# A change to a kernel

A Trainium2 kernel in raw Bass. Each change is traced through the code before it is run; then its result is given, and at the end why.

## The inputs

The reference program's inputs, by name, type and shape:

~~~text
x: float32 [16, 128, 128]
ctx_2048: float32 [16, 128, 256]
mask_S_fk1: float32 [128]
mask_S_fk0: float32 [128]
L0_xattn_Wq: float32 [128, 1024]
L0_xattn_Wk: float32 [256, 1024]
L0_xattn_Wv: float32 [256, 1024]
L0_xattn_Wo: float32 [1024, 128]
L0_xattn_bo: float32 [128]
L0_xattn_token_indices_A: int32 [2]
L0_xattn_token_indices_B: int32 [2]
L1_xattn_Wq: float32 [128, 1024]
L1_xattn_Wk: float32 [256, 1024]
L1_xattn_Wv: float32 [256, 1024]
L1_xattn_Wo: float32 [1024, 128]
L1_xattn_bo: float32 [128]
L1_xattn_token_indices_A: int32 [2]
L1_xattn_token_indices_B: int32 [2]
L2_xattn_wq: float32 [128, 128]
L2_xattn_wk: float32 [256, 32]
L2_xattn_wv: float32 [256, 32]
L2_xattn_wo: float32 [128, 128]
L2_xattn_norm_w: float32 [128]
L3_xattn_Wq: float32 [128, 1024]
L3_xattn_Wk: float32 [256, 1024]
L3_xattn_Wv: float32 [256, 1024]
L3_xattn_Wo: float32 [1024, 128]
L3_xattn_bo: float32 [128]
L3_xattn_token_indices_A: int32 [2]
L3_xattn_token_indices_B: int32 [2]
~~~

## The kernel

This version passes the check below. Parts that the changes do not touch are left out, as marked.

~~~python
from contextlib import ExitStack
import concourse.bass as bass
from concourse import mybir
F32 = mybir.dt.float32
F32R = mybir.dt.float32r
ALU = mybir.AluOpType
ACT = mybir.ActivationFunctionType
AX = mybir.AxisListType
P = 128
B, T, C = 16, 128, 128
CT, KT = 256, 2
HEADS, HD = 16, 64
INNER = HEADS * HD
PAIRS = HEADS // 2
KV, RD = 4, 8
REP = HEADS // KV
GB = 2
G = B // GB
GT = GB * T
SLOTS = 8
SUPPRESS = 20.0
EPS = 1e-5
FAR = 3.4e38
CHUNK = 3 * 256
WV0 = 4 * CHUNK
WCOLS = WV0 + KT * INNER
WIDE = 3
NARROW_AT = 2 * G
LAST_AT = 3 * G
def build_program(nc, x, ctx_in, masks, tokens, wq, wk, wv, wo, bo, nwq, nwk, nwv, nwo, nw, out):
    with ExitStack() as stack:
        def sb(name, shape, dt=F32):
            return stack.enter_context(nc.sbuf_tensor(name, shape, dt))
        def sem(name):
            return stack.enter_context(nc.semaphore(name))
# ... lines 36 to 45 left out
        v_sb = sb("v_sb", [P, GB, INNER])
# ... lines 47 to 53 left out
        mean_w = sb("mean_w", [P, 1])
        alpha = sb("alpha", [P, T], F32R)
        sel = sb("sel", [P, WIDE, T], F32R)
        bias = sb("bias", [P, WIDE, T])
        bo_sb = sb("bo_sb", [P, WIDE])
        nw_sb = sb("nw_sb", [P, 1])
        eps_sb = sb("eps_sb", [P, 1])
        nw_h, nw_l = sb("nw_h", [P, 8, P], F32R), sb("nw_l", [P, 8, P], F32R)
        nwo_h, nwo_l = sb("nwo_h", [P, REP, C], F32R), sb("nwo_l", [P, REP, C], F32R)
        sq = sb("sq", [P, B * T])
        last_x = sb("last_x", [P, GT])
        result_sb = sq
        root = sb("root", [P, B])
# ... lines 67 to 84 left out
        NK = KV * GT
        NK_AT = [0, 2 * GT * PAIRS - NK]
        nk_h, nk_l = ([k[:, at:at + NK].rearrange("p (g t) -> p g t", g=KV) for at in NK_AT]
                      for k in (k_hf, k_lf))
        nq_h, nq_l = ([q[:, e * REP * GT:(e + 1) * REP * GT].rearrange("p (r t) -> p r t", r=REP)
                       for e in range(2)] for q in (q_hf, q_lf))
        nv = [v_sb[:, e, 0:GB * P].rearrange("p (b n) -> p b n", b=GB) for e in range(2)]
        def bank(name):
            return stack.enter_context(nc.psum_tensor(name, [P, 512], F32))
        ps_s = [bank("ps_s0"), bank("ps_s1")]
        ps_t = bank("ps_t")
        ps_o = bank("ps_o")
        ps_k = bank("ps_k")
        ps_q = bank("ps_q")
        ps_v = bank("ps_v")
# ... lines 100 to 110 left out
        k_ready, k_hi, k_lo = sem("k_ready"), sem("k_hi"), sem("k_lo")
        q_ready, q_hi, q_lo = sem("q_ready"), sem("q_hi"), sem("q_lo")
        v_ready, v_copied = sem("v_ready"), sem("v_copied")
        nk_ready, nk_hi, nk_lo = sem("nk_ready"), sem("nk_hi"), sem("nk_lo")
        nq_ready, nq_hi, nq_lo = sem("nq_ready"), sem("nq_hi"), sem("nq_lo")
        nv_ready, nv_copied = sem("nv_ready"), sem("nv_copied")
# ... lines 117 to 134 left out
        sq_ready, mean_ready, root_ready = sem("sq_ready"), sem("mean_ready"), sem("root_ready")
        inv_ready, peak_ready = sem("inv_ready"), sem("peak_ready")
        fin_t, fin_copied, stored = sem("fin_t"), sem("fin_copied"), sem("stored")
        def wait(eng, semaphore, value):
            if not isinstance(value, int) or value > 0:
                eng.wait_ge(semaphore, value)
        PIECES = {"wide": {0: [("k", 2, 0)], 1: [("v", 0, 0), ("q", 2, 0)], 2: [("k", 3, 0)],
                           3: [("v", 1, 0), ("q", 3, 0)], 4: [("k", 0, 1)], 5: [("v", 2, 0), ("q", 0, 1)],
                           6: [("k", 1, 1)], 7: [("q", 1, 1), ("v", 3, 0)]},
                  "narrow": {2: [("nv", 0, 0)], 4: [("nk", 0, 1)], 5: [("nq", 0, 1)], 7: [("nq", 1, 1)]}}
        FIRST_PIECES = [("k", 0), ("q", 0), ("k", 1), ("q", 1)]
        TLAG, PLAG, OLAG = 2, 3, 4
        XS_AT = 4
        UPDATE_AT = 5
        REFRESH = {0: 0, 3: 1, 5: 2, 6: 3, 7: 4}
        REFRESH_5 = 3
        REFRESH_WO = {1: 0, 3: 1, 5: 2, 7: 3}
        EARLY = 2 * (G - 2)
        MEAN_AT = 6
        def pieces(u, cur, nxt):
            found = []
            for kind, mine, ahead in (("wide", cur == "wide", nxt == "wide"),
                                      ("narrow", cur == "narrow", nxt == "narrow")):
                found += [p for p in PIECES[kind].get(u, ()) if (ahead if p[2] else mine)]
            return found
        def chunk(t, c):
            if c < 4:
                return t[:, c * CHUNK:(c + 1) * CHUNK]
            n = KT * INNER // 2
            return t[:, WV0 + (c - 4) * n:WV0 + (c - 3) * n]
        def o_bank(kind, step_of_slot, u):
            turns = kind == "narrow" and not (isinstance(step_of_slot, int) and step_of_slot == LAST_AT - 1)
            return ps_k if turns and u % 2 else ps_o
        def nk_bank(g):
            return ps_k if isinstance(g, int) and g == 0 else ps_v
        def raw(layer, c):
            if layer == 0 and c == 2:
                return probsT[:, :, :, :].rearrange("p r h t -> p (r h t)")[:, 0:CHUNK]
            turn = (c + (c > 2)) % 2 if layer == 0 else c % 2
            return w_raw[:, turn, 0:CHUNK if c < 4 else KT * INNER // 2]
        def raw_free(layer, c):
            if layer == 0:
                return {3: 1, 4: 2, 5: 4}.get(c, 0)
            return 6 * layer + max(c - 1, 0)
        def step_cols(g):
            return bass.ds(g * GT, GT)
        def walk(eng, step):
            w, n = "wide", "narrow"
            step(0, 0, 0, 0, None, w, w)
            with eng.Fori(1, G - 2) as s:
                step(s, s, s, 0, w, w, w)
            step(G - 2, G - 2, G - 2, 0, w, w, w)
            step(G - 1, G - 1, G - 1, 0, w, w, w)
            step(G, G, 0, 1, w, w, w)
            with eng.Fori(G + 1, 2 * G - 1) as s:
                step(s, s, s - G, 1, w, w, w)
            step(2 * G - 1, 2 * G - 1, G - 1, 1, w, w, n)
            step(NARROW_AT, 2 * G, 0, None, w, n, n)
            step(NARROW_AT + 1, 2 * G, 1, None, n, n, n)
            with eng.Fori(1, G // 2 - 1) as i:
                for e in range(2):
                    step(2 * i + (NARROW_AT + e), 2 * G, 2 * i + e, None, n, n, n, e)
            step(LAST_AT - 2, 2 * G, G - 2, None, n, n, n)
            step(LAST_AT - 1, 2 * G, G - 1, None, n, n, w)
            step(LAST_AT, 2 * G, 0, 2, n, w, w)
            with eng.Fori(1, G - 1) as g:
                step(g + LAST_AT, g + 2 * G, g, 2, w, w, w)
            step(4 * G - 1, 3 * G - 1, G - 1, 2, w, w, None)
        block = stack.enter_context(nc.Block())
        @block.sync
        def _(sp):
            def load_chunk(layer, c):
                wait(sp, w_hi, raw_free(layer, c))
                wait(sp, w_lo, raw_free(layer, c))
                dst = raw(layer, c)
                if c < 4:
                    cols = slice(256 * c, 256 * c + 256)
                    dst = dst.rearrange("p (m n) -> p m n", m=3)
                    sp.dma_start(dst[:, 0:KT, :],
                                 wk[layer].rearrange("(k p) n -> p k n", p=P)[:, :, cols]).then_inc(w_loaded[c], 16)
                    sp.dma_start(dst[:, KT, :], wq[layer, :, cols]).then_inc(w_loaded[c], 16)
                else:
                    sp.dma_start(dst.rearrange("p (k n) -> p k n", k=KT),
                                 wv[layer].rearrange("(k p) n -> p k n", p=P)[:, :, 512 * (c - 4):512 * (c - 3)])\
                      .then_inc(w_loaded[c], 16)
            def load_wo(layer, part):
                wait(sp, wo_hi, 4 * layer + part - 1)
                wait(sp, wo_lo, 4 * layer + part - 1)
                sp.dma_start(wo_raw[:, part % 2, :, :],
                             wo[layer, 256 * part:256 * part + 256].rearrange("(a p) n -> p a n", p=P))\
                  .then_inc(wo_loaded[part], 16)
            def load_cv(g, b, after):
                if after is not None:
                    wait(sp, after[0], after[1])
                for dst, src in ((cv_h, c_h), (cv_l, c_l)):
                    sp.dma_start(dst[:, b, :, :].bitcast(F32), src[:, :, bass.ds(g * GT + b * T, T)].bitcast(F32))\
                      .then_inc(cv_loaded[b], 16)
            def refresh(layer):
                s = G * layer + G - 1
                sp.wait_ge(q_ready, 4 * s + 1)
                sp.wait_ge(k_ready, 4 * s + 1)
                load_chunk(layer + 1, 0)
                for b in range(GB):
                    load_cv(G - 1, b, (v_ready, 4 * s - 1 + b))
                sp.wait_ge(q_ready, 4 * s + 2)
                sp.wait_ge(k_ready, 4 * s + 2)
                load_chunk(layer + 1, 1)
                sp.wait_ge(q_ready, 4 * s + 3)
                sp.wait_ge(k_ready, 4 * s + 3)
                load_chunk(layer + 1, 2)
                sp.wait_ge(q_ready, 4 * s + 4)
                sp.wait_ge(k_ready, 4 * s + 4)
                load_chunk(layer + 1, 3)
                sp.wait_ge(v_ready, 4 * s + 2)
                load_chunk(layer + 1, 4)
                load_cv(0, 0, (v_ready, 4 * s + 3))
                sp.wait_ge(y_ready, 4 * s + 1)
                load_wo(layer + 1, 0)
                load_cv(0, 1, (v_ready, 4 * s + 4))
                load_chunk(layer + 1, 5)
                for part in range(1, 4):
                    sp.wait_ge(y_ready, 4 * s + part + 1)
                    load_wo(layer + 1, part)
            for h in range(2):
                sp.dma_start(ctx_raw[h].rearrange("p (b c) -> p b c", c=CT),
                             ctx_in[8 * h:8 * h + 8].rearrange("b t c -> t b c")).then_inc(ctx_loaded[h], 16)
# ... lines 261 to 308 left out
            def store(g):
                wait(sp, fin_copied, g + 1)
                sp.dma_start(out[bass.ds(g * GB, GB)].rearrange("b t c -> t b c"),
                             result_sb[:, step_cols(g)].rearrange("p (b c) -> p b c", b=GB)).then_inc(stored, 16)
# ... lines 313 to 333 left out
            def clear(ap):
                cleared[0] += 1
                pool.memset(ap.bitcast(F32), 0.0).then_inc(k_cleared, 1)
                pool.wait_ge(k_cleared, cleared[0])
# ... lines 338 to 347 left out
            def squares(t, g):
                wait(pool, x_updated, t)
                xg = xT[:, step_cols(g)]
                pool.tensor_tensor(sq[:, step_cols(g)], xg, xg, ALU.mult).then_inc(sq_ready, 1)
            def clear_parity(t, e, after):
                wait(pool, scores_ready, 8 * t + after)
                for k in (k_hf, k_lf):
                    clear(k[:, NK_AT[e]:NK_AT[e] + NK])
# ... lines 356 to 378 left out
        def _(pe):
            def three(out_ap, lhs, rhs, first, last):
                (a_h, a_l), (b_h, b_l) = lhs, rhs
                pe.matmul(out_ap, a_h, b_l, start=first, stop=False, skip_group_check=True)
                pe.matmul(out_ap, a_l, b_h, start=False, stop=False, skip_group_check=True)
                return pe.matmul(out_ap, a_h, b_h, start=False, stop=last, skip_group_check=True)
# ... lines 385 to 407 left out
            def weights_wait(chunks):
                pe.wait_ge(w_hi, chunks)
                pe.wait_ge(w_lo, chunks)
# ... lines 411 to 430 left out
            def v_piece(t, s, i):
                b, half = i % 2, i // 2
                wait(pe, v_copied, 4 * s + i)
                wait(pe, cv_loaded[b], 32 * (t + 1))
                for k in range(KT):
                    at = WV0 + half * KT * 512 + k * 512
                    mm = three(ps_v[:, :], (cv_h[:, b, k, :], cv_l[:, b, k, :]),
                               (w_h[:, at:at + 512], w_l[:, at:at + 512]), k == 0, k == KT - 1)
                mm.then_inc(v_ready, 1)
            def nk_piece(g):
                wait(pe, nk_hi, g)
                wait(pe, nk_lo, g)
                dst = nk_bank(g)[:, 0:GT]
                for k in range(KT):
                    mm = three(dst, (nw_h[:, 4 + k, :], nw_l[:, 4 + k, :]),
                               (c_h[:, k, step_cols(g)], c_l[:, k, step_cols(g)]), k == 0, k == KT - 1)
                mm.then_inc(nk_ready, 1)
            def nq_piece(t, g, half):
                wait(pe, nq_hi, 2 * g + half)
                wait(pe, nq_lo, 2 * g + half)
                wait(pe, xs_hi, t + 1)
                wait(pe, xs_lo, t + 1)
                for i in range(2):
                    r = 2 * half + i
                    mm = three(ps_q[:, i * GT:(i + 1) * GT], (nw_h[:, r, :], nw_l[:, r, :]),
                               (xs_h[:, :], xs_l[:, :]), True, True)
                mm.then_inc(nq_ready, 1)
            def nv_piece(t, g):
                wait(pe, nv_copied, g)
                for b in range(GB):
                    wait(pe, cv_loaded[b], 32 * (t + 1))
                    for k in range(KT):
                        mm = three(ps_v[:, b * P:(b + 1) * P], (cv_h[:, b, k, :], cv_l[:, b, k, :]),
                                   (nw_h[:, 6 + k, :], nw_l[:, 6 + k, :]), k == 0, k == KT - 1)
                mm.then_inc(nv_ready, 1)
            def scores_wide(n, s, u):
                jj, b = u // 2, u % 2
# ... lines 468 to 471 left out
                for p in range(2):
                    pair, tok = 2 * jj + p, slice(b * T, (b + 1) * T)
                    mm = three(ps_s[u % 2][:, p * 2 * T:(p + 1) * 2 * T].rearrange("p (h t) -> p h t", h=2),
                               (q_h[:, pair, tok], q_l[:, pair, tok]),
                               (k_h[:, pair, :, tok], k_l[:, pair, :, tok]), True, True)
                mm.then_inc(scores_ready, 1)
            def scores_narrow(n, g, e, u):
                r, b = u // 2, u % 2
                wait(pe, exp_done, n - 1)
                if u == 0:
                    wait(pe, nk_hi, g + 1)
                    wait(pe, nk_lo, g + 1)
                if u in (0, 4):
                    wait(pe, nq_hi, 2 * g + u // 4 + 1)
                    wait(pe, nq_lo, 2 * g + u // 4 + 1)
                tok = slice(b * T, (b + 1) * T)
                three(ps_s[u % 2][:, :].rearrange("p (h t) -> p h t", h=4),
                      (nq_h[e][:, r, tok], nq_l[e][:, r, tok]),
                      (nk_h[e][:, :, tok], nk_l[e][:, :, tok]), True, True).then_inc(scores_ready, 1)
            def transposes(n, u):
                wait(pe, norm_done, n + 1)
                wait(pe, pt_copied, n)
                for h in range(4):
                    mm = pe.transpose(ps_t[:, h * T:(h + 1) * T], probs[:, u % 4, h, :], ident[:, :])
                mm.then_inc(pt_ready, 1)
            def weigh(n, t, u, kind, e, v_count):
                wait(pe, pt_copied, n + 1)
                bk = o_bank(kind, t, u)
                turns = kind == "narrow" and not (isinstance(t, int) and (t == LAST_AT - 1 or
                                                                          t == NARROW_AT and u == 0))
                wait(pe, o_hi, n - turns)
                wait(pe, o_lo, n - turns)
                if kind == "narrow" and isinstance(t, int) and t == NARROW_AT and u == 1:
                    pe.wait_ge(root_ready, 1)
                wait(pe, v_copied if kind == "wide" else nv_copied, v_count)
                jj, b = u // 2, u % 2
                for h in range(4):
                    if kind == "wide":
                        a, p = h % 2, h // 2
                        at = (4 * jj + h) * HD
                        mm = pe.matmul(bk[a * HD:(a + 1) * HD, p * T:(p + 1) * T], v_sb[:, b, at:at + HD],
                                       probsT[:, u % 2, h, :], start=True, stop=True)
                    else:
                        mm = pe.matmul(bk[32 * h:32 * h + 32, 0:T], nv[e][:, b, 32 * h:32 * h + 32],
                                       probsT[:, u % 2, h, :], start=True, stop=True)
                mm.then_inc(o_ready, 1)
            def y_piece(t, jj, kind, n_wo):
                wait(pe, o_hi, 8 * t + 2 * jj + 2)
                wait(pe, o_lo, 8 * t + 2 * jj + 2)
                if jj == 0:
                    wait(pe, x_updated, t)
                if kind == "wide":
                    pe.wait_ge(wo_hi, n_wo)
                    pe.wait_ge(wo_lo, n_wo)
                    for a in range(2):
                        mm = three(ps_y[:, 0:GT], (wo_h[:, 2 * jj + a, :], wo_l[:, 2 * jj + a, :]),
                                   (o_h[:, jj % 2, a, :], o_l[:, jj % 2, a, :]), jj + a == 0, jj + a == 4)
                else:
                    mm = three(ps_y[:, 0:GT], (nwo_h[:, jj, :], nwo_l[:, jj, :]),
                               (o_h[:, jj % 2, 0, :], o_l[:, jj % 2, 0, :]), jj == 0, jj == 3)
                mm.then_inc(y_ready, 1)
            def means(bk, first, last):
                pe.wait_ge(sq_ready, (last + 1) // GB)
                for b in range(first, last):
                    mm = pe.matmul(bk[:, b:b + 1], sq[:, b * T:(b + 1) * T], mean_w[:, :], start=True, stop=True)
                mm.then_inc(mean_ready, 1)
            def result(g):
                wait(pe, x_updated, g + (LAST_AT + 1))
                for b in range(GB):
                    mm = pe.transpose(ps_v[:, b * P:(b + 1) * P], last_x[:, b * T:(b + 1) * T], ident[:, :])
                mm.then_inc(fin_t, 1)
            def step(t, s, g, layer, prv, cur, nxt, e=None):
                first = isinstance(s, int) and isinstance(g, int) and g == 0
# ... lines 545 to 549 left out
                for u in range(SLOTS):
# ... lines 551 to 557 left out
                    for what, i, ahead in pieces(u, cur, nxt):
# ... lines 559 to 567 left out
                        elif what == "q":
# ... lines 569 to 572 left out
                            if cur == "narrow" and i == 0:
                                pe.wait_ge(nq_hi, 2 * G)
                                pe.wait_ge(nq_lo, 2 * G)
                            q_piece(t + ahead, s_next if ahead else s, i)
                        elif what == "v":
                            if first:
                                weights_wait(6 * layer + 5 + i // 2)
                            if i == 0 and prv == "narrow":
                                pe.wait_ge(nv_copied, G)
                            if i == 3 and layer == 2 and not first:
                                wait(pe, fin_copied, g)
                            v_piece(t, s, i)
                        elif what == "nk":
                            if cur == "wide":
                                pe.wait_ge(k_hi, 8 * G)
                                pe.wait_ge(k_lo, 8 * G)
                                pe.wait_ge(nw_hi, 2)
                                pe.wait_ge(nw_lo, 2)
                            else:
                                wait(pe, nv_copied, g + 1)
                            nk_piece(g_next)
                        elif what == "nq":
                            if cur == "wide" and i == 0:
                                pe.wait_ge(q_hi, 8 * G)
                                pe.wait_ge(q_lo, 8 * G)
                            nq_piece(t + 1, g_next, i)
                        elif what == "nv":
                            if first:
                                pe.wait_ge(v_copied, 8 * G)
                            elif not isinstance(t, int) or t > NARROW_AT + 1:
                                pe.wait_ge(root_ready, 2)
                            nv_piece(t, g)
                    if u == MEAN_AT and isinstance(t, int) and t == NARROW_AT - 1:
                        pe.wait_ge(nk_hi, 1)
                        pe.wait_ge(nk_lo, 1)
                        means(ps_k, 0, EARLY)
                    if u == MEAN_AT and isinstance(t, int) and t == NARROW_AT + 1:
                        pe.wait_ge(nk_hi, 3)
                        pe.wait_ge(nk_lo, 3)
                        means(ps_v, EARLY, B)
                    if u % 2 == 0 and (u == 6 or prv):
                        jj = (u // 2 + 1) % 4
                        if u == 6:
                            y_piece(t, 0, cur, None if layer is None else 4 * layer + 1 if first
                                    else 4 * layer + 4)
                        else:
                            y_piece(t - 1, jj, prv, 4 * (layer + 1) if layer is not None and not first
                                    else 4 * layer if layer is not None and prv == "wide" else 8)
                    if not (prv is None and u < PLAG):
# ... lines 622 to 624 left out
                            count = 4 * s + (2 * (m // 4) + m % 2 + 1 if m >= 0 else 0)
                        else:
                            count = g + 1 if m >= 0 else (G if cur == "wide" else g)
                        weigh(n - PLAG, t if m >= 0 else t - 1, m % 8, kind, e if m >= 0 else (1 if cur == "wide" else 1 - (e or 0)),
                              count)
                    if layer == 2 and u == UPDATE_AT + 1 and not first:
                        wait(pe, v_copied, 4 * s + 3)
                        result(g - 1)
            pe.wait_ge(setup_hi, 12)
            pe.wait_ge(setup_lo, 8)
            for what, i in FIRST_PIECES:
                weights_wait(i + 1)
                if what == "k":
                    k_piece(0, 0, i)
                else:
                    q_piece(0, 0, i)
            pe.wait_ge(k_cleared, 4)
            pe.wait_ge(bias_ready, 1)
            walk(pe, step)
            t = 4 * G
            for m in (2, 1):
                transposes(8 * t - m, 8 - m)
                if m == 2:
                    y_piece(t - 1, 1, "wide", 12)
                weigh(8 * t - m - 1, t - 1, 7 - m, "wide", None, 12 * G)
            weigh(8 * t - 1, t - 1, 7, "wide", None, 12 * G)
            y_piece(t - 1, 2, "wide", 12)
            y_piece(t - 1, 3, "wide", 12)
            pe.wait_ge(fin_copied, G - 1)
            result(G - 1)
        @block.scalar
        def _(act):
# ... lines 657 to 665 left out
            def split(layer, c):
                act.wait_ge(w_loaded[c], (32 if c < 4 else 16) * (layer + 1))
                act.activation(chunk(w_h, c), raw(layer, c), ACT.Copy).then_inc(w_hi, 1)
            def split_wo(layer, part):
                act.wait_ge(wo_loaded[part], 16 * (layer + 1))
                a = slice(2 * part, 2 * part + 2)
                act.activation(wo_h[:, a, :], wo_raw[:, part % 2, :, :], ACT.Copy).then_inc(wo_hi, 1)
            def split_narrow():
                act.wait_ge(columns_loaded, 16 * 2)
                act.wait_ge(narrow_loaded, 16 * (REP * 5 + 4))
                act.activation(nw_h[:, :, :], nw_raw, ACT.Copy).then_inc(nw_hi, 1)
                act.activation(nwo_h[:, :, :], nwo_raw, ACT.Copy).then_inc(nw_hi, 1)
            def split_x(g, kind, after, used):
                wait(act, x_updated, after)
                if used is not None:
                    wait(act, used[0], used[1])
                if kind == "wide":
                    act.activation(xs_h[:, :], xT[:, step_cols(g)], ACT.Copy).then_inc(xs_hi, 1)
                else:
                    act.activation(xs_h[:, :], xT[:, step_cols(g)], ACT.Identity, scale=nw_sb[:, 0:1])\
                       .then_inc(xs_hi, 1)
            def k_upper(s, jj):
                wait(act, k_ready, 4 * s + jj + 1)
                src = ps_k[:, :].rearrange("p (a t) -> p a t", a=2)
                for half in range(2):
                    rows = slice(64 * half, 64 * half + 64)
                    last = act.activation(k_h[rows, 2 * jj:2 * jj + 2, half, :], src[rows], ACT.Copy)
                last.then_inc(k_hi, 1)
            def q_upper(s, jj):
                wait(act, q_ready, 4 * s + jj + 1)
                act.activation(q_h[:, 2 * jj:2 * jj + 2, :], ps_q[:, :].rearrange("p (a t) -> p a t", a=2),
                               ACT.Copy, scale=-HD ** -0.5).then_inc(q_hi, 1)
            def v_copy(s, i):
                wait(act, v_ready, 4 * s + i + 1)
                act.activation(v_sb[:, i % 2, 512 * (i // 2):512 * (i // 2) + 512], ps_v[:, :], ACT.Copy)\
                   .then_inc(v_copied, 1)
            def nk_upper(g, e):
                wait(act, nk_ready, g + 1)
                for h in range(KV):
                    rows = slice(32 * h, 32 * h + 32)
                    last = act.activation(nk_h[e][rows, h, :], nk_bank(g)[rows, 0:GT], ACT.Copy)
                last.then_inc(nk_hi, 1)
            def nq_upper(g, e, half):
                wait(act, nq_ready, 2 * g + half + 1)
                act.activation(nq_h[e][:, 2 * half:2 * half + 2, :],
                               ps_q[:, :].rearrange("p (a t) -> p a t", a=2), ACT.Copy,
                               scale=RD ** -0.5).then_inc(nq_hi, 1)
            def nv_copy(g, e):
                wait(act, nv_ready, g + 1)
                act.activation(nv[e], ps_v[:, 0:GB * P].rearrange("p (b n) -> p b n", b=GB), ACT.Copy)\
                   .then_inc(nv_copied, 1)
            def roots(bk, first, last, count):
                act.wait_ge(mean_ready, count)
                act.activation(root[:, first:last], bk[:, first:last], ACT.Sqrt, bias=eps_sb[:, :])\
                   .then_inc(root_ready, 1)
            def result_copy(g):
                wait(act, fin_t, g + 1)
                act.activation(result_sb[:, step_cols(g)], ps_v[:, 0:GB * C], ACT.Copy).then_inc(fin_copied, 1)
            def exps(n, u, kind, e):
                wait(act, max_ready, n + 1)
                wait(act, pt_ready, n - 3)
                scale = -1.0 if kind == "wide" else inv[:, e, u % 2:u % 2 + 1]
                for h in range(4):
                    last = act.activation(probs[:, u % 4, h, :], ps_s[u % 2][:, h * T:(h + 1) * T], ACT.Exp,
                                          scale=scale, bias=nmax[:, u % 4, h:h + 1],
                                          accum_out=den[:, u % 4, h:h + 1])
                last.then_inc(exp_done, 1)
            def o_upper(t, n, m, kind):
                wait(act, o_ready, n + 1)
                wait(act, y_ready, 4 * t + m // 2 - 1)
                jj, b = m % 8 // 2, m % 2
                src = o_bank(kind, t if m >= 0 else t - 1, m % 8)
                if kind == "wide":
                    act.activation(o_h[:, jj % 2, :, b * T:(b + 1) * T],
                                   src[:, 0:2 * T].rearrange("p (a t) -> p a t", a=2), ACT.Copy)\
                       .then_inc(o_hi, 1)
                else:
                    act.activation(o_h[:, jj % 2, 0, b * T:(b + 1) * T], src[:, 0:T], ACT.Copy)\
                       .then_inc(o_hi, 1)
            def upper(s, s_next, g_next, e_next, g, e, found, clears):
                for what, i, ahead in found:
                    if what in clears and i == clears[what][0]:
                        act.wait_ge(k_cleared, clears[what][1])
                    if what == "k":
                        k_upper(s_next if ahead else s, i)
                    elif what == "q":
                        q_upper(s_next if ahead else s, i)
                    elif what == "v":
                        v_copy(s, i)
                    elif what == "nk":
                        nk_upper(g_next, e_next)
                    elif what == "nq":
                        nq_upper(g_next, e_next, i)
                    elif what == "nv":
                        nv_copy(g, e)
            def step(t, s, g, layer, prv, cur, nxt, e=None):
                last = isinstance(g, int) and g == G - 1
                known = isinstance(t, int)
                if e is None:
                    e = g % 2 if cur == "narrow" else 1
                s_next = s + (cur == "wide")
                g_next = 0 if last else g + 1
                e_next = 0 if cur == "wide" else 1 - e
                clears = {NARROW_AT - 1: {"nk": (0, 6)}, NARROW_AT: {"nk": (0, 8)}, LAST_AT - 1: {"k": (0, 10)},
                          LAST_AT: {"k": (3, 12)}}.get(t, {}) if known else {}
                for u in range(SLOTS):
                    n, m = 8 * t + u, u - OLAG
                    if not (prv is None and m < 0):
                        o_upper(t, n - OLAG, m, cur if m >= 0 else prv)
                    if layer == 2 and u == UPDATE_AT + 2 and not (known and g == 0):
                        result_copy(g - 1)
                    if u:
                        upper(s, s_next, g_next, e_next, g, e, pieces(u - 1, cur, nxt), clears)
                    elif prv:
                        upper(s - 1, s, g, e, g, e, pieces(7, prv, cur), {})
                    if known and t in (G - 1, NARROW_AT - 1) and u in REFRESH:
                        split(layer + 1, REFRESH[u])
                    if known and t == 0:
                        if u == 0:
                            for c in range(3, 5):
                                split(0, c)
                        if u == REFRESH_5:
                            split(0, 5)
                        if u in REFRESH_WO:
                            split_wo(0, REFRESH_WO[u])
                        if u == SLOTS - 1:
                            split_narrow()
                    if known and t in (G, NARROW_AT):
                        if u == REFRESH_5:
                            split(t // G, 5)
                        if u in REFRESH_WO:
                            split_wo(t // G, REFRESH_WO[u])
                    if u == XS_AT and nxt:
                        if cur == "wide":
                            used = (q_ready, 4 * s + 4)
                        else:
                            used = (nq_ready, 2 * g + 2)
                        split_x(g_next, nxt, 0 if layer == 0 and not last else t - 6, used)
                    if u == MEAN_AT + 1 and known and t == NARROW_AT - 1:
                        roots(ps_k, 0, EARLY, 1)
                    if u == MEAN_AT + 1 and known and t == NARROW_AT + 1:
                        roots(ps_v, EARLY, B, 2)
                    exps(n, u, cur, e)
            act.wait_ge(setup_hi, 12)
            for c in range(3):
                split(0, c)
                if c == 0:
                    split_x(0, "wide", 0, None)
                if c == 1:
                    for what, i in FIRST_PIECES:
                        (k_upper if what == "k" else q_upper)(0, i)
            walk(act, step)
            v_copy(3 * G - 1, 3)
            for m in range(OLAG, 0, -1):
                o_upper(4 * G, 32 * G - m, -m, "wide")
            result_copy(G - 1)
        @block.vector
        def _(dve):
            done = [0]
            def then(ins):
                done[0] += 1
                ins.then_inc(rows_step, 1)
                dve.wait_ge(rows_step, done[0])
# ... lines 829 to 861 left out
            def split(layer, c):
                dve.wait_ge(w_hi, 6 * layer + c + 1)
                dve.tensor_tensor(chunk(w_l, c), raw(layer, c), chunk(w_h, c).bitcast(F32),
                                  ALU.subtract).then_inc(w_lo, 1)
# ... lines 866 to 875 left out
            def split_x(t, g, kind):
                wait(dve, xs_hi, t + 1)
                if kind == "wide":
                    dve.tensor_tensor(xs_l[:, :], xT[:, step_cols(g)], xs_h[:, :].bitcast(F32), ALU.subtract)\
                       .then_inc(xs_lo, 1)
                else:
                    dve.scalar_tensor_tensor(out=xs_l[:, :], in0=xT[:, step_cols(g)], scalar=nw_sb[:, 0:1],
                                             in1=xs_h[:, :].bitcast(F32), op0=ALU.mult, op1=ALU.subtract)\
                       .then_inc(xs_lo, 1)
# ... lines 885 to 912 left out
            def update_x(t, g, layer):
                wait(dve, y_ready, 4 * t + 4)
                xg = xT[:, step_cols(g)]
                if layer is None:
                    dve.tensor_tensor(xg, ps_y[:, 0:GT], xg, ALU.add).then_inc(x_updated, 1)
                else:
                    dve.scalar_tensor_tensor(out=xg if layer < 2 else last_x[:, :], in0=ps_y[:, 0:GT],
                                             scalar=bo_sb[:, layer:layer + 1], in1=xg, op0=ALU.add,
                                             op1=ALU.add).then_inc(x_updated, 1)
# ... lines 922 to 929 left out
            def maxima(n, u):
                wait(dve, scores_ready, n + 1)
                dve.tensor_reduce(peak[:, u % 4, :], ps_s[u % 2][:, :].rearrange("p (h t) -> p h t", h=4),
                                  AX.X, ALU.max, negate=True).then_inc(peak_ready, 1)
            def scale_maxima(g, u, e):
                wait(dve, peak_ready, 8 * g + u + 1)
                dve.tensor_scalar(nmax[:, u % 4, :], peak[:, u % 4, :], inv[:, e, u % 2:u % 2 + 1], None,
                                  ALU.mult).then_inc(max_ready, 1)
            def sums(n, u):
                wait(dve, exp_done, n + 1)
                dve.reciprocal(rden[:, u % 4, :], den[:, u % 4, :]).then_inc(rden_ready, 1)
            def pt_copy(n, u):
                wait(dve, pt_ready, n + 1)
                wait(dve, o_ready, n - 1)
                dve.tensor_copy(probsT[:, u % 2, :, :], ps_t[:, :].rearrange("p (h t) -> p h t", h=4))\
                   .then_inc(pt_copied, 1)
            def o_lower(t, n, m, kind):
                wait(dve, o_hi, n + 1)
                jj, b = m % 8 // 2, m % 2
                src = o_bank(kind, t if m >= 0 else t - 1, m % 8)
                tok = slice(b * T, (b + 1) * T)
                if kind == "wide":
                    dve.tensor_tensor(o_l[:, jj % 2, :, tok], src[:, 0:2 * T].rearrange("p (a t) -> p a t", a=2),
                                      o_h[:, jj % 2, :, tok].bitcast(F32), ALU.subtract).then_inc(o_lo, 1)
                else:
                    dve.tensor_tensor(o_l[:, jj % 2, 0, tok], src[:, 0:T],
                                      o_h[:, jj % 2, 0, tok].bitcast(F32), ALU.subtract).then_inc(o_lo, 1)
# ... lines 957 to 966 left out
            def step(t, s, g, layer, prv, cur, nxt, e=None):
                first = isinstance(g, int) and g == 0
                last = isinstance(g, int) and g == G - 1
                known = isinstance(t, int)
                if e is None:
                    e = g % 2 if cur == "narrow" else 1
                s_next = s + (cur == "wide")
                g_next = 0 if last else g + 1
                e_next = 0 if cur == "wide" else 1 - e
                for u in range(SLOTS):
                    n = 8 * t + u
                    if cur == "wide":
                        if not (prv is None and u < 1):
                            sums(n - 1, (u - 1) % 8)
                        minima(n, u, layer)
                    else:
                        if u == 0:
                            dve.wait_ge(root_ready, 2 if not known or g >= EARLY // GB else 1)
                            dve.reciprocal(inv[:, e, :], root[:, bass.ds(g * GB, GB)]).then_inc(inv_ready, 1)
                        maxima(n, u)
                        sums(n - 1, (u - 1) % 8)
                        if u == 0:
                            wait(dve, inv_ready, g + 1)
                        scale_maxima(g, u, e)
                    m = u - OLAG
                    if not (prv is None and m < 0):
                        o_lower(t, n - OLAG, m, cur if m >= 0 else prv)
                    if not (prv is None and u < TLAG):
                        pt_copy(n - TLAG, (u - TLAG) % 8)
                    if u == UPDATE_AT and prv:
                        update_x(t - 1, G - 1 if first else g - 1,
                                 (layer if not first else layer - 1) if layer is not None and prv == "wide"
                                 else 1 if prv == "wide" else None)
                    if u:
                        lower(s, s_next, g_next, e_next, pieces(u - 1, cur, nxt))
                    elif prv:
                        lower(s - 1, s, g, e, pieces(7, prv, cur))
                    if known and t in (G - 1, NARROW_AT - 1) and u in REFRESH:
                        split(layer + 1, REFRESH[u])
                    if known and t == 0:
                        if u == 0:
                            for c in range(3, 5):
                                split(0, c)
                        if u == REFRESH_5:
                            split(0, 5)
                        if u in REFRESH_WO:
                            split_wo(0, REFRESH_WO[u])
                        if u == SLOTS - 1:
                            split_narrow()
                    if known and t in (G, NARROW_AT):
                        if u == REFRESH_5:
                            split(t // G, 5)
                        if u in REFRESH_WO:
                            split_wo(t // G, REFRESH_WO[u])
                    if u == XS_AT and nxt:
                        split_x(t + 1, g_next, nxt)
# ... lines 1023 to 1029 left out
                if c == 1:
                    for what, i in FIRST_PIECES:
                        (k_lower if what == "k" else q_lower)(0, i)
            dve.wait_ge(columns_loaded, 16 * 2)
            walk(dve, step)
            sums(32 * G - 1, 7)
            o_lower(4 * G, 32 * G - 4, -4, "wide")
            pt_copy(32 * G - 2, 6)
            o_lower(4 * G, 32 * G - 3, -3, "wide")
            pt_copy(32 * G - 1, 7)
            for m in (-2, -1):
                o_lower(4 * G, 32 * G + m, m, "wide")
            update_x(4 * G - 1, G - 1, 2)
def kernel(**inputs):
    import numpy as _np
    import concourse.bacc as _bacc
    from concourse import mybir as _mybir
    from concourse.bass_utils import run_bass_kernel_spmd as _run
    a = {k: _np.asarray(v) for k, v in inputs.items()}
    wide = ("L0", "L1", "L3")
    def stacked(name):
        return _np.stack([a[f"{w}_xattn_{name}"] for w in wide])
    arrays = {
        "x": a["x"], "ctx_in": a["ctx_2048"], "masks": _np.stack([a["mask_S_fk1"], a["mask_S_fk0"]]),
        "tokens": _np.stack([stacked("token_indices_A"), stacked("token_indices_B")], axis=1),
        "wq": stacked("Wq"), "wk": stacked("Wk"), "wv": stacked("Wv"), "wo": stacked("Wo"), "bo": stacked("bo").T,
        "nwq": a["L2_xattn_wq"], "nwk": a["L2_xattn_wk"], "nwv": a["L2_xattn_wv"], "nwo": a["L2_xattn_wo"],
        "nw": a["L2_xattn_norm_w"][:, None],
    }
    arrays = {f"in_{k}": _np.ascontiguousarray(v) for k, v in arrays.items()}
    nc = _bacc.Bacc("TRN2", target_bir_lowering=False, num_devices=1)
    args = [nc.dram_tensor(k, v.shape, _mybir.dt.from_np(v.dtype), kind="ExternalInput").ap()
            for k, v in arrays.items()]
    args.append(nc.dram_tensor("out_x", (B, T, C), _mybir.dt.float32, kind="ExternalOutput").ap())
    build_program(nc, *args)
    r = _run(nc, [arrays], core_ids=[0])
    return r.results[0]["out_x"]
~~~

## The check

Each version is built for the chip and then run in the instruction-level simulator with its race detector on. The run must end, and the outputs must be finite and agree with the reference within bounds. A version can fail by a data race, a semaphore race, a deadlock, NaN or inf, wrong values, a read of memory that it has not written, or a refusal by the build. The simulator fills memory that was never written with NaN and refuses most reads of bytes that still belong to an earlier tile.

## Change 1, to the kernel above

~~~diff
--- before.py
+++ after.py
@@ -138,19 +138,19 @@
         def wait(eng, semaphore, value):
             if not isinstance(value, int) or value > 0:
                 eng.wait_ge(semaphore, value)
-        PIECES = {"wide": {0: [("k", 2, 0)], 1: [("v", 0, 0), ("q", 2, 0)], 2: [("k", 3, 0)],
-                           3: [("v", 1, 0), ("q", 3, 0)], 4: [("k", 0, 1)], 5: [("v", 2, 0), ("q", 0, 1)],
-                           6: [("k", 1, 1)], 7: [("q", 1, 1), ("v", 3, 0)]},
-                  "narrow": {2: [("nv", 0, 0)], 4: [("nk", 0, 1)], 5: [("nq", 0, 1)], 7: [("nq", 1, 1)]}}
+        PIECES = {"wide": {0: [("v", 0, 0), ("q", 2, 0)], 1: [("k", 2, 0)], 2: [("v", 1, 0), ("q", 3, 0)],
+                           3: [("k", 3, 0)], 4: [("v", 2, 0), ("q", 0, 1)], 5: [("k", 0, 1)],
+                           6: [("v", 3, 0), ("q", 1, 1)], 7: [("k", 1, 1)]},
+                  "narrow": {2: [("nv", 0, 0)], 5: [("nk", 0, 1), ("nq", 0, 1)], 7: [("nq", 1, 1)]}}
         FIRST_PIECES = [("k", 0), ("q", 0), ("k", 1), ("q", 1)]
-        TLAG, PLAG, OLAG = 2, 3, 4
-        XS_AT = 4
-        UPDATE_AT = 5
+        TLAG, PLAG, OLAG = 3, 4, 5
+        XS_AT = 3
+        UPDATE_AT = 6
         REFRESH = {0: 0, 3: 1, 5: 2, 6: 3, 7: 4}
-        REFRESH_5 = 3
-        REFRESH_WO = {1: 0, 3: 1, 5: 2, 7: 3}
+        REFRESH_5 = 2
+        REFRESH_WO = {2: 0, 4: 1, 6: 2, 7: 3}
         EARLY = 2 * (G - 2)
-        MEAN_AT = 6
+        MEAN_AT = 4
         def pieces(u, cur, nxt):
             found = []
             for kind, mine, ahead in (("wide", cur == "wide", nxt == "wide"),
@@ -197,7 +197,8 @@
             step(LAST_AT - 2, 2 * G, G - 2, None, n, n, n)
             step(LAST_AT - 1, 2 * G, G - 1, None, n, n, w)
             step(LAST_AT, 2 * G, 0, 2, n, w, w)
-            with eng.Fori(1, G - 1) as g:
+            step(LAST_AT + 1, 2 * G + 1, 1, 2, w, w, w)
+            with eng.Fori(2, G - 1) as g:
                 step(g + LAST_AT, g + 2 * G, g, 2, w, w, w)
             step(4 * G - 1, 3 * G - 1, G - 1, 2, w, w, None)
         block = stack.enter_context(nc.Block())
@@ -231,27 +232,21 @@
                       .then_inc(cv_loaded[b], 16)
             def refresh(layer):
                 s = G * layer + G - 1
-                sp.wait_ge(q_ready, 4 * s + 1)
-                sp.wait_ge(k_ready, 4 * s + 1)
-                load_chunk(layer + 1, 0)
-                for b in range(GB):
-                    load_cv(G - 1, b, (v_ready, 4 * s - 1 + b))
-                sp.wait_ge(q_ready, 4 * s + 2)
-                sp.wait_ge(k_ready, 4 * s + 2)
-                load_chunk(layer + 1, 1)
-                sp.wait_ge(q_ready, 4 * s + 3)
-                sp.wait_ge(k_ready, 4 * s + 3)
-                load_chunk(layer + 1, 2)
-                sp.wait_ge(q_ready, 4 * s + 4)
-                sp.wait_ge(k_ready, 4 * s + 4)
-                load_chunk(layer + 1, 3)
-                sp.wait_ge(v_ready, 4 * s + 2)
+                def chunk_of_pairs(c):
+                    sp.wait_ge(q_ready, 4 * s + c + 1)
+                    sp.wait_ge(k_ready, 4 * s + c + 1)
+                    load_chunk(layer + 1, c)
+                load_cv(G - 1, 0, (v_ready, 4 * s - 1))
+                chunk_of_pairs(0)
+                load_cv(G - 1, 1, (v_ready, 4 * s))
+                for c in range(1, 4):
+                    chunk_of_pairs(c)
+                load_cv(0, 0, (v_ready, 4 * s + 3))
                 load_chunk(layer + 1, 4)
-                load_cv(0, 0, (v_ready, 4 * s + 3))
+                load_cv(0, 1, (v_ready, 4 * s + 4))
+                load_chunk(layer + 1, 5)
                 sp.wait_ge(y_ready, 4 * s + 1)
                 load_wo(layer + 1, 0)
-                load_cv(0, 1, (v_ready, 4 * s + 4))
-                load_chunk(layer + 1, 5)
                 for part in range(1, 4):
                     sp.wait_ge(y_ready, 4 * s + part + 1)
                     load_wo(layer + 1, part)
@@ -501,8 +496,6 @@
                                                                           t == NARROW_AT and u == 0))
                 wait(pe, o_hi, n - turns)
                 wait(pe, o_lo, n - turns)
-                if kind == "narrow" and isinstance(t, int) and t == NARROW_AT and u == 1:
-                    pe.wait_ge(root_ready, 1)
                 wait(pe, v_copied if kind == "wide" else nv_copied, v_count)
                 jj, b = u // 2, u % 2
                 for h in range(4):
@@ -530,10 +523,10 @@
                     mm = three(ps_y[:, 0:GT], (nwo_h[:, jj, :], nwo_l[:, jj, :]),
                                (o_h[:, jj % 2, 0, :], o_l[:, jj % 2, 0, :]), jj == 0, jj == 3)
                 mm.then_inc(y_ready, 1)
-            def means(bk, first, last):
+            def means(first, last):
                 pe.wait_ge(sq_ready, (last + 1) // GB)
                 for b in range(first, last):
-                    mm = pe.matmul(bk[:, b:b + 1], sq[:, b * T:(b + 1) * T], mean_w[:, :], start=True, stop=True)
+                    mm = pe.matmul(ps_q[:, b:b + 1], sq[:, b * T:(b + 1) * T], mean_w[:, :], start=True, stop=True)
                 mm.then_inc(mean_ready, 1)
             def result(g):
                 wait(pe, x_updated, g + (LAST_AT + 1))
@@ -579,8 +572,8 @@
                                 weights_wait(6 * layer + 5 + i // 2)
                             if i == 0 and prv == "narrow":
                                 pe.wait_ge(nv_copied, G)
-                            if i == 3 and layer == 2 and not first:
-                                wait(pe, fin_copied, g)
+                            if i == 0 and layer == 2 and not (isinstance(g, int) and g < 2):
+                                wait(pe, fin_copied, g - 1)
                             v_piece(t, s, i)
                         elif what == "nk":
                             if cur == "wide":
@@ -592,27 +585,24 @@
                                 wait(pe, nv_copied, g + 1)
                             nk_piece(g_next)
                         elif what == "nq":
-                            if cur == "wide" and i == 0:
-                                pe.wait_ge(q_hi, 8 * G)
-                                pe.wait_ge(q_lo, 8 * G)
+                            if i == 0 and isinstance(t, int) and t in (NARROW_AT - 1, NARROW_AT + 1):
+                                pe.wait_ge(root_ready, 1 if t < NARROW_AT else 2)
                             nq_piece(t + 1, g_next, i)
                         elif what == "nv":
                             if first:
                                 pe.wait_ge(v_copied, 8 * G)
-                            elif not isinstance(t, int) or t > NARROW_AT + 1:
-                                pe.wait_ge(root_ready, 2)
                             nv_piece(t, g)
                     if u == MEAN_AT and isinstance(t, int) and t == NARROW_AT - 1:
-                        pe.wait_ge(nk_hi, 1)
-                        pe.wait_ge(nk_lo, 1)
-                        means(ps_k, 0, EARLY)
+                        pe.wait_ge(q_hi, 8 * G)
+                        pe.wait_ge(q_lo, 8 * G)
+                        means(0, EARLY)
                     if u == MEAN_AT and isinstance(t, int) and t == NARROW_AT + 1:
-                        pe.wait_ge(nk_hi, 3)
-                        pe.wait_ge(nk_lo, 3)
-                        means(ps_v, EARLY, B)
-                    if u % 2 == 0 and (u == 6 or prv):
+                        pe.wait_ge(nq_hi, 4)
+                        pe.wait_ge(nq_lo, 4)
+                        means(EARLY, B)
+                    if u % 2 and (u == 7 or prv):
                         jj = (u // 2 + 1) % 4
-                        if u == 6:
+                        if u == 7:
                             y_piece(t, 0, cur, None if layer is None else 4 * layer + 1 if first
                                     else 4 * layer + 4)
                         else:
@@ -628,7 +618,7 @@
                         weigh(n - PLAG, t if m >= 0 else t - 1, m % 8, kind, e if m >= 0 else (1 if cur == "wide" else 1 - (e or 0)),
                               count)
                     if layer == 2 and u == UPDATE_AT + 1 and not first:
-                        wait(pe, v_copied, 4 * s + 3)
+                        wait(pe, v_copied, 4 * s + 4)
                         result(g - 1)
             pe.wait_ge(setup_hi, 12)
             pe.wait_ge(setup_lo, 8)
@@ -642,12 +632,12 @@
             pe.wait_ge(bias_ready, 1)
             walk(pe, step)
             t = 4 * G
-            for m in (2, 1):
-                transposes(8 * t - m, 8 - m)
-                if m == 2:
+            for u in range(PLAG):
+                if u < TLAG:
+                    transposes(8 * t + u - TLAG, u + 8 - TLAG)
+                if u == 1:
                     y_piece(t - 1, 1, "wide", 12)
-                weigh(8 * t - m - 1, t - 1, 7 - m, "wide", None, 12 * G)
-            weigh(8 * t - 1, t - 1, 7, "wide", None, 12 * G)
+                weigh(8 * t + u - PLAG, t - 1, u + 8 - PLAG, "wide", None, 12 * G)
             y_piece(t - 1, 2, "wide", 12)
             y_piece(t - 1, 3, "wide", 12)
             pe.wait_ge(fin_copied, G - 1)
@@ -714,9 +704,9 @@
                 wait(act, nv_ready, g + 1)
                 act.activation(nv[e], ps_v[:, 0:GB * P].rearrange("p (b n) -> p b n", b=GB), ACT.Copy)\
                    .then_inc(nv_copied, 1)
-            def roots(bk, first, last, count):
+            def roots(first, last, count):
                 act.wait_ge(mean_ready, count)
-                act.activation(root[:, first:last], bk[:, first:last], ACT.Sqrt, bias=eps_sb[:, :])\
+                act.activation(root[:, first:last], ps_q[:, first:last], ACT.Sqrt, bias=eps_sb[:, :])\
                    .then_inc(root_ready, 1)
             def result_copy(g):
                 wait(act, fin_t, g + 1)
@@ -772,8 +762,8 @@
                     n, m = 8 * t + u, u - OLAG
                     if not (prv is None and m < 0):
                         o_upper(t, n - OLAG, m, cur if m >= 0 else prv)
-                    if layer == 2 and u == UPDATE_AT + 2 and not (known and g == 0):
-                        result_copy(g - 1)
+                    if layer == 2 and u == 0 and not (known and g < 2):
+                        result_copy(g - 2)
                     if u:
                         upper(s, s_next, g_next, e_next, g, e, pieces(u - 1, cur, nxt), clears)
                     elif prv:
@@ -802,9 +792,9 @@
                             used = (nq_ready, 2 * g + 2)
                         split_x(g_next, nxt, 0 if layer == 0 and not last else t - 6, used)
                     if u == MEAN_AT + 1 and known and t == NARROW_AT - 1:
-                        roots(ps_k, 0, EARLY, 1)
+                        roots(0, EARLY, 1)
                     if u == MEAN_AT + 1 and known and t == NARROW_AT + 1:
-                        roots(ps_v, EARLY, B, 2)
+                        roots(EARLY, B, 2)
                     exps(n, u, cur, e)
             act.wait_ge(setup_hi, 12)
             for c in range(3):
@@ -815,7 +805,7 @@
                     for what, i in FIRST_PIECES:
                         (k_upper if what == "k" else q_upper)(0, i)
             walk(act, step)
-            v_copy(3 * G - 1, 3)
+            result_copy(G - 2)
             for m in range(OLAG, 0, -1):
                 o_upper(4 * G, 32 * G - m, -m, "wide")
             result_copy(G - 1)
@@ -984,10 +974,10 @@
                             dve.wait_ge(root_ready, 2 if not known or g >= EARLY // GB else 1)
                             dve.reciprocal(inv[:, e, :], root[:, bass.ds(g * GB, GB)]).then_inc(inv_ready, 1)
                         maxima(n, u)
-                        sums(n - 1, (u - 1) % 8)
                         if u == 0:
                             wait(dve, inv_ready, g + 1)
                         scale_maxima(g, u, e)
+                        sums(n - 1, (u - 1) % 8)
                     m = u - OLAG
                     if not (prv is None and m < 0):
                         o_lower(t, n - OLAG, m, cur if m >= 0 else prv)
@@ -1033,12 +1023,10 @@
             dve.wait_ge(columns_loaded, 16 * 2)
             walk(dve, step)
             sums(32 * G - 1, 7)
-            o_lower(4 * G, 32 * G - 4, -4, "wide")
-            pt_copy(32 * G - 2, 6)
-            o_lower(4 * G, 32 * G - 3, -3, "wide")
-            pt_copy(32 * G - 1, 7)
-            for m in (-2, -1):
+            for m in range(-OLAG, 0):
                 o_lower(4 * G, 32 * G + m, m, "wide")
+                if m < TLAG - OLAG + 1:
+                    pt_copy(32 * G + m + (OLAG - TLAG), m + (OLAG - TLAG) + 8)
             update_x(4 * G - 1, G - 1, 2)
 def kernel(**inputs):
     import numpy as _np
~~~

### Trace

1. Hunks, in order.
   - PIECES and constants: k, q, v, nk slots move. TLAG/PLAG/OLAG go 2/3/4 to 3/4/5, XS_AT 3, UPDATE_AT 6, MEAN_AT 4, REFRESH_5 2, REFRESH_WO {2,4,6,7}.
   - walk: LAST_AT+1 is peeled off and the last loop starts at 2.
   - refresh: the cv, chunk and wo loads are reordered.
   - weigh: the `root_ready` 1 wait goes.
   - means/roots: bank ps_k/ps_v becomes ps_q.
   - PE step: fin_copied, nq, nv and mean waits change, and y_piece moves to odd u.
   - result: waits v_copied 4s+4.
   - PE epilogue: loops over PLAG.
   - ACT: result_copy moves to u==0 with g-2. Its tail drops v_copy and adds result_copy(G-2).
   - DVE narrow: sums follows scale_maxima.
   - DVE epilogue: one loop over -OLAG..-1.

2. Steady lags, at slot n. PE does transposes(n-3) and weigh(n-4); DVE does pt_copy(n-3) and o_lower(n-5); ACT does o_upper(n-5). weigh(n-4) needs pt_copied n-3, given by pt_copy(n-4) in DVE slot n-1. Wide weigh needs o_hi n-4, given by o_upper(n-5) at the head of ACT slot n. exps(n) needs pt_ready n-3, given by transposes(n-4) in PE slot n-1. The four-deep `probs[:, u % 4` still holds, and two-deep probsT is guarded by `wait(dve, o_ready, n - 1)`.

3. y_piece. At u=1, jj=1 needs o_hi 8(t-1)+4, and o_upper(8t-5) sits in ACT slot u=0. At u=3 and u=5 the o_upper calls are at u=2 and u=4; jj=0 at u=7 has its second at u=6. update_x at DVE u=6 needs y_ready 4t, given at PE u=5. `wait(pe, x_updated, t)` at u=7 then follows it. No cycle.

4. Pieces and xs. Orders 2,3,0,1 of k and q and 0..3 of v are kept. split_x at u=3 waits q_ready 4s+4, from q3 at PE u=2, before q0 at u=4. Does q2 now run before its weights, because k2 used to precede it? At u=0 of a layer's first step v0 comes first with `weights_wait(6 * layer + 5 + i // 2)`, which covers chunk 2. For ahead q0 and q1, the q lines are left out; however the xs waits in the related printed pieces come after ACT's and DVE's splits of chunks 0 and 1 at u=0 and u=3. No fault can be drawn from these lines.

5. Refresh. Chunk c waits for q_ready and k_ready 4s+c+1. Chunk 4 follows `(v_ready, 4 * s + 3)`, so v0 and v1 are finished. Chunk 5 follows 4s+4. Split 4 is at u=7, split 5 at the next u=2, and v2 uses it at u=4. wo part 0 follows y_ready 4s+1 and is split at u=2; parts 1, 2, 3 become available after PE u=1, 3, 5 and are split at u=4, 6, 7. The first-step sync loads are left out, so their order is not judged.

6. Means in ps_q. At t=15, u=4, q_hi and q_lo 64 are waited; q3 was at u=2. roots is at ACT u=5, and nq half 0 at PE u=5 waits root_ready 1. At t=17, nq_hi 4 is waited and nq half 0 waits root_ready 2. The removed weigh wait guarded ps_k against means, no longer there; nk(0) in ps_k is consumed before scores_narrow u=0, which waits nk_hi 1 and nk_lo 1. The removed nv wait guarded means in ps_v, also gone.

7. ps_v and result. result(g-1) at u=7 waits v_copied 4s+4, supplied by v_copy(s,3) at ACT u=7. result_copy(g-2) runs at u=0, for g=2 copying group 0. v0 at g waits fin_copied g-1: at g=2, 1; at g=7, 6. The tail supplies result_copy(6), making fin_copied 7, which result(7) awaits. The removed v_copy tail is right, because v3 at u=6 is copied at u=7 inside the walk.

8. Narrow order on DVE. scale_maxima(n) overwrites nmax of n-4. sums(n-2) in the previous slot already waited exp_done n-1, so exps(n-4) is over.

9. PE epilogue, G=8, t=32, 8t=256. Inside the walk slots 0..255 cover transposes up to 252 and weigh up to 251. u=0: transposes(253, 5), weigh(252). u=1: transposes(254), y jj=1, weigh(253). u=2: transposes(255), weigh(254). u=3: weigh(255). Each transposes call ends with one `mm.then_inc(pt_ready, 1)`, so the sequence gives 256 increments for n=0..255. The walk's own transposes call is among left-out lines, but `wait(pe, pt_copied, n)` and the printed exact waits fix this one-per-slot numbering.

10. DVE epilogue: does the loop do exactly three copies? The last copy in the walk, at n=255, is pt_copy(252). The needed ones are 253, 254, 255. The code is `for m in range(-OLAG, 0)`, so m = -5,-4,-3,-2,-1, with `if m < TLAG - OLAG + 1`. That bound is 3-5+1 = -1. m=-5 passes: pt_copy(256-5+2=253, 5). m=-4: pt_copy(254, 6). m=-3: pt_copy(255, 7). m=-2 is also less than -1: pt_copy(256, 8).

11. Following the fourth copy. pt_copy(256, 8) begins with `wait(dve, pt_ready, n + 1)`, a wait for 257. PE's last transpose is 255, bringing 256, and after it PE has only weigh, y_piece and result, none of which raises pt_ready. The slot argument 8 would index probsT by 8 % 2 = 0, so no build error comes from it. DVE stops there, before o_lower at m=-1 and `update_x(4 * G - 1, G - 1, 2)`.

12. Consequences. o_lo stays at 255, so y_piece(31, 3), which waits o_lo 256, never starts. x_updated stays at 31, result(7) cannot run, and result_copy(7) and the last store wait for ever. Earlier waits in that DVE tail are met: o_lower(251) has o_hi from ACT's tail, and pt_copy(253) has PE's epilogue u=0.

13. Weighing. The steady-state moves and bank changes close on printed waits. The left-out lines leave small doubts, but the extra copy is certain on every schedule: one wait for 257 against 256 increments. The forecast is a hang at the end of the run, with DVE, then PE, ACT and the sync queue stuck.

Verdict before the run: it deadlocks (chance of passing: 3 in 100).

### Result

The version failed with a data race.

~~~text
RaceCondition: Single-core race (core 0)
READ(v_sb) without proper synchronization with prior op WRITE(v_sb) which is Activation instruction #1366, but this READ is only synchronized with Activation instructions through #1365.
Prior Instruction I-8076 : ACT Activation wait:S[v_ready]>=66 out=[dt.float32@v_sb_set+1024:[[2048, 128], [1, 512]]] in=[dt.float32@ps_v_set:[[512, 128], [1, 512]], 0, 1, 0] func=ActivationFunctionType.Copy  update:S[v_copied]++1
Current Instruction I-5071 :  PE Matmult wait:S[nv_copied]>=8 out=[dt.float32@ps_o_set:[[512, 32], [1, 128]]] in=[dt.float32@probsT_set+512:[[1024, 128], [1, 128]], dt.float32@v_sb_set+1152:[[2048, 128], [1, 32]]] start_tensor_calc=True stop_tensor_calc=True tile_size=(128, 32) tile_position=(0, 0) 
~~~

## Trying a fix

The writer is `v_copy`: `v_ready` 66 is 4*16+1+1, so s=16, i=1, at `LAST_AT`, writing `v_sb[:, 1, 0:512]` (1024 to 1535). The reader's 1152 is `nv[1]`, b=1; `nv_copied` 8 marks the last narrow step, and `probsT` 512 an odd slot. Lag `PLAG` 4 leaves narrow weighs for u=0 to 3 of `LAST_AT`, but the new `PIECES` puts v1 at u=2, before the weighs of slots 6 and 7. Formerly v1 at u=3 followed all three. A repair must hold the copy until `o_ready` 8*24=192; an ACT wait keeps the new order. `v0` writes the half that narrow step 6 finished with. Steps 10 and 11 also stand: the DVE tail makes a fourth `pt_copy`, so its bound is mended.

~~~diff
--- before.py
+++ after.py
@@ -765,4 +765,6 @@
                     if layer == 2 and u == 0 and not (known and g < 2):
                         result_copy(g - 2)
+                    if known and t == LAST_AT and u == 3:
+                        act.wait_ge(o_ready, 8 * t)
                     if u:
                         upper(s, s_next, g_next, e_next, g, e, pieces(u - 1, cur, nxt), clears)
@@ -1026,5 +1028,5 @@
             for m in range(-OLAG, 0):
                 o_lower(4 * G, 32 * G + m, m, "wide")
-                if m < TLAG - OLAG + 1:
+                if m < TLAG - OLAG:
                     pt_copy(32 * G + m + (OLAG - TLAG), m + (OLAG - TLAG) + 8)
             update_x(4 * G - 1, G - 1, 2)
~~~

The wait puts both late weighs before the v1 copy. It should not deadlock: `weigh(191)` needs `o_hi` 191, given by `o_upper(190)` just ahead of the wait, and `pt_copied` 192 from DVE slot 2; `exps` of slot 3 is not needed. The tail now copies 253, 254 and 255 only. The risk lies in layer 2's result path and in left-out lines of Pool and the sync queue, which the race may have hidden. Chance of passing: 82 in 100.

The patched version passed the check.

The run confirms that the two edits together pass; the patched version was not run on a chip. The wait cures the race: ACT copies v1 only once weigh 191 has finished. The bound was not tested alone. "A repair must hold the copy until `o_ready`" is too strong: issuing v1 behind weigh 191 on PE would order it through `v_ready`.

## Why change 1 failed

A wait on a semaphore orders what follows it only behind the work that is ordered before the increments it counts. Before the change, weigh 191 stood ahead of v1's matmul on PE, so `v_ready` covered the read. Afterwards `v_ready` 66 covers the weighs only through 189, and the wait in `o_upper` of 190, just ahead of the copy, stops at `o_ready` 191, one short. On hardware the read could take wrong values: the Trainium skill's architecture overview calls unsynchronised access by independent engines a real hazard.

The trace in hindsight. No step visited `v_sb` as memory shared by `v_copy` and `nv`. Step 4 closed the v pieces on "0..3 of v are kept", checking only their order among themselves, and step 7 followed their PSUM bank, `ps_v`. The trace never asked whether the narrow values were dead when wide v pieces returned. `nv = [v_sb[:, e, 0:GB * P]` beside `v_sb[:, i % 2, 512 * (i // 2):...]` shows the overlap. Step 2's own lag, weigh(n-4), puts slot 191 at u=3, one slot after v1's new place.

Steps 10 to 12 stand on a recount: the fourth copy is real. No run showed that hang, for it lies at the kernel's end, after the race at t=24, so step 13's forecast of a hang as the failure is wrong. Its sentence that the steady-state moves "close on printed waits" fails at this phase switch: no wait ordered v1's copy at its new place after weigh 191. In the patched version `m < TLAG - OLAG` admits -5 to -3, three copies.

To carry over. When a change lengthens a consumer's lag or moves a producer earlier, recheck at each phase switch every buffer that both phases alias: find the slot of the last old read and that of the first new write, and what orders the write after the read.
